# A change to a kernel

A Trainium2 kernel in Tile. Each change is traced through the code before it is run; then its result is given, and at the end why.

## The inputs

From the reference program:

~~~python
kernel_name = 'mk_prb_d1_jaxref_r8_0ee447'
~~~

The reference program's inputs, by name, type and shape:

~~~text
L0_attn_hidden_states: float32 [8, 256, 512]
L0_attn_Wq: float32 [4096, 512]
L0_attn_bq: float32 [4096]
L0_attn_Wk: float32 [1024, 512]
L0_attn_bk: float32 [1024]
L0_attn_Wv: float32 [1024, 512]
L0_attn_bv: float32 [1024]
L0_attn_Wo: float32 [512, 4096]
L0_attn_M: float32 [8, 128, 128]
L0_attn_z: float32 [8, 128]
L0_ffn_w: int8 [512, 512]
L0_ffn_w_scale: float32 [512, 512]
L0_ffn_b: float32 [512]
~~~

## The kernel

This version passes the check below.

~~~python
from contextlib import ExitStack
import concourse.bass as bass
import concourse.tile as tile
from concourse import mybir
from concourse.masks import make_identity
from concourse._compat import with_exitstack
F32 = mybir.dt.float32
F32R = mybir.dt.float32r
I8 = mybir.dt.int8
I32 = mybir.dt.int32
AF = mybir.ActivationFunctionType
ALU = mybir.AluOpType
PSUM = bass.MemoryType.PSUM
P = 128
T = 2048
C = 512
KC = C // P
H = 8
G = 4
D = 128
HD = H * D
NT = T // P
BT = 4
BLK = BT * P
NB = T // BLK
HC = C // 2
ZW = HC + 2
LN_EPS = 1e-5
DEN_EPS = 1e-6
LAG = 3
@with_exitstack
def attn_ffn_kernel(ctx: ExitStack, tc: tile.TileContext, x, wqT, bqT, woT, mT, zT, w8, wscale, b, out):
    nc = tc.nc
    xv = x.rearrange("(p t) c -> p t c", t=NT)
    ov = out.rearrange("(p t) c -> p t c", t=NT)
    const = ctx.enter_context(tc.tile_pool(name="const", bufs=1))
    wts = ctx.enter_context(tc.tile_pool(name="wts", bufs=1))
    stage = ctx.enter_context(tc.tile_pool(name="stage", bufs=3))
    xp = ctx.enter_context(tc.tile_pool(name="xp", bufs=2))
    work = ctx.enter_context(tc.tile_pool(name="work", bufs=2))
    sigp = ctx.enter_context(tc.tile_pool(name="sigp", bufs=LAG + 2))
    accp = ctx.enter_context(tc.tile_pool(name="accp", bufs=9))
    small = ctx.enter_context(tc.tile_pool(name="small", bufs=4))
    psp = ctx.enter_context(tc.tile_pool(name="psp", bufs=2, space=PSUM))
    psq = ctx.enter_context(tc.tile_pool(name="psq", bufs=2, space=PSUM))
    pst = ctx.enter_context(tc.tile_pool(name="pst", bufs=1, space=PSUM))
    pso = ctx.enter_context(tc.tile_pool(name="pso", bufs=1, space=PSUM))
    ident = const.tile([P, P], F32, name="ident")
    make_identity(nc, ident)
    neg_half = const.tile([P, 1], F32, name="neg_half")
    nc.gpsimd.memset(neg_half, -0.5)
    b_b = const.tile([P, C], F32, name="b_b")
    bq = const.tile([P, H], F32, name="bq")
    bq_neg = const.tile([P, H], F32, name="bq_neg")
    bq_one = const.tile([P, H], F32, name="bq_one")
    zt = const.tile([P, H], F32, name="zt")
    wq_hi = wts.tile([P, KC, HD], F32R, name="wq_hi")
    wq_lo = wts.tile([P, KC, HD], F32R, name="wq_lo")
    wd_hi = wts.tile([P, KC, C], F32R, name="wd_hi")
    wd_lo = wts.tile([P, KC, C], F32R, name="wd_lo")
    mw_hi = wts.tile([P, H, 2, ZW], F32R, name="mw_hi")
    mw_lo = wts.tile([P, H, 2, ZW], F32R, name="mw_lo")
    def split(hi, lo, src, eng=None):
        nc.scalar.copy(hi, src)
        (eng or nc.vector).tensor_tensor(lo, src, hi.bitcast(F32), ALU.subtract)
    xbs = {}
    def load_x(blk, cuts=1):
        xb = xp.tile([P, BT, C], F32, tag="x", name=f"x_{blk}")
        n = BT // cuts
        for i in range(0, BT, n):
            nc.sync.dma_start(out=xb[:, i:i + n, :], in_=xv[:, blk * BT + i:blk * BT + i + n, :])
        xbs[blk] = xb
    wo_raw = {}
    def load_wo(h):
        wr = stage.tile([P, G, C], F32, tag="big", name=f"wo_{h}")
        nc.sync.dma_start(out=wr, in_=woT[h])
        wo_raw[h] = wr
    def mw(h):
        wr = wo_raw.pop(h)
        nc.gpsimd.tensor_tensor(wr[:, 0:2, :], wr[:, 0:2, :], wr[:, 2:4, :], ALU.add)
        nc.vector.tensor_tensor(wr[:, 0, :], wr[:, 0, :], wr[:, 1, :], ALU.add)
        pm = pso.tile([P, 2, HC], F32, tag="o", name=f"pm_{h}")
        nc.tensor.matmul(pm.rearrange("p a f -> p (a f)"), lhsT=mt[:, h, :], rhs=wr[:, 0, :], start=True, stop=True)
        split(mw_hi[:, h, :, 0:HC], mw_lo[:, h, :, 0:HC], pm)
    xTs = {}
    accs = {}
    def layernorm(t):
        blk, i = divmod(t, BT)
        if i == 0:
            xTs[blk] = (xp.tile([P, KC, BLK], F32R, tag="xh", name=f"xh_{blk}"),
                        xp.tile([P, KC, BLK], F32R, tag="xl", name=f"xl_{blk}"))
        xt = xbs[blk][:, i, :]
        st = small.tile([P, 6], F32, tag="st", name=f"st_{t}")
        nc.vector.bn_stats(st, xt)
        mv = small.tile([P, 2], F32, tag="mv", name=f"mv_{t}")
        nc.vector.bn_aggr(mv, st)
        ve = small.tile([P, 1], F32, tag="ve", name=f"ve_{t}")
        nc.vector.tensor_scalar(ve, mv[:, 1:2], LN_EPS, None, ALU.add)
        rstd = small.tile([P, 1], F32, tag="rstd", name=f"rstd_{t}")
        nc.gpsimd.tensor_tensor(rstd, ve, neg_half, ALU.pow)
        xn = work.tile([P, C], F32, tag="xn", name=f"xn_{t}")
        nc.vector.tensor_scalar(xn, xt, mv[:, 0:1], rstd, ALU.subtract, ALU.mult)
        tp = pst.tile([P, KC, P], F32, tag="tp", name=f"xtp_{t}")
        for k in range(KC):
            nc.tensor.transpose(tp[:, k, :], xn[:, k * P:(k + 1) * P], ident)
        hi, lo = xTs[blk]
        cols = slice(i * P, (i + 1) * P)
        split(hi[:, :, cols], lo[:, :, cols], tp)
    def residual(t):
        blk, i = divmod(t, BT)
        acc = accp.tile([P, 2, HC], F32, tag="acc", name=f"acc_{t}")
        nc.gpsimd.tensor_tensor(acc.rearrange("p a f -> p (a f)"), xbs[blk][:, i, :], b_b, ALU.add)
        accs[t] = acc
    ops = {}
    def ffn(t, ks):
        blk, i = divmod(t, BT)
        hi, lo = xTs[blk]
        cols = slice(i * P, (i + 1) * P)
        if ks[0] == 0:
            ops[t] = pso.tile([P, 2, HC], F32, tag="o", name=f"ffn_{t}")
        o = ops[t].rearrange("p a f -> p (a f)")
        for k in ks:
            nc.tensor.matmul(o, lhsT=hi[:, k, cols], rhs=wd_hi[:, k, :], start=k == 0, stop=False)
            nc.tensor.matmul(o, lhsT=hi[:, k, cols], rhs=wd_lo[:, k, :], start=False, stop=False)
            nc.tensor.matmul(o, lhsT=lo[:, k, cols], rhs=wd_hi[:, k, :], start=False, stop=k == KC - 1)
        if ks[-1] == KC - 1:
            nc.vector.tensor_tensor(accs[t], ops.pop(t), accs[t], ALU.add)
    qs = {}
    sigs = {}
    def query(blk, h, k):
        hi, lo = xTs[blk]
        cols = slice(h * D, (h + 1) * D)
        if k == 0:
            qs[blk, h] = psq.tile([P, BLK], F32, tag="q", name=f"q_{blk}_{h}")
        q = qs[blk, h]
        nc.tensor.matmul(q, lhsT=wq_hi[:, k, cols], rhs=hi[:, k, :], start=k == 0, stop=False)
        nc.tensor.matmul(q, lhsT=wq_hi[:, k, cols], rhs=lo[:, k, :], start=False, stop=False)
        nc.tensor.matmul(q, lhsT=wq_lo[:, k, cols], rhs=hi[:, k, :], start=False, stop=k == KC - 1)
    def sigma(blk, h):
        q = qs.pop((blk, h))
        e = work.tile([P, BLK], F32, tag="e", name=f"e_{blk}_{h}")
        nc.scalar.activation(e, q, AF.Relu, bias=bq_neg[:, h:h + 1], scale=-1.0)
        nc.scalar.activation(e, e, AF.Exp, scale=-1.0)
        nc.vector.scalar_tensor_tensor(e, q, bq_one[:, h:h + 1], e, ALU.add, ALU.max)
        sh = sigp.tile([P, BLK], F32R, tag="sh", name=f"sh_{blk}_{h}")
        sl = sigp.tile([P, BLK], F32R, tag="sl", name=f"sl_{blk}_{h}")
        split(sh, sl, e, nc.gpsimd)
        sigs[blk, h] = sh, sl
    def output(blk, h, i):
        t = blk * BT + i
        sh, sl = sigs[blk, h]
        cols = slice(i * P, (i + 1) * P)
        o = psp.tile([P, 2, 512], F32, tag="p", name=f"p_{t}_{h}")
        passes = ((sh, mw_hi), (sh, mw_lo), (sl, mw_hi))
        for n, (s, m) in enumerate(passes):
            first, last = n == 0, n == len(passes) - 1
            nc.tensor.matmul(o[:, 0, 0:ZW], lhsT=s[:, cols], rhs=m[:, h, 0, :], start=first, stop=last)
            nc.tensor.matmul(o[:, 1, 0:HC], lhsT=s[:, cols], rhs=m[:, h, 1, 0:HC], start=first, stop=last)
        den = small.tile([P, 1], F32, tag="den", name=f"den_{t}_{h}")
        nc.vector.tensor_scalar(den, o[:, 0, HC:HC + 1], DEN_EPS, None, ALU.add)
        nc.vector.reciprocal(den, den)
        acc = accs[t]
        nc.vector.scalar_tensor_tensor(acc, o[:, :, 0:HC], den, acc, ALU.mult, ALU.add)
        if h == H - 1:
            nc.sync.dma_start(out=ov[:, t, :], in_=acc.rearrange("p a f -> p (a f)"))
    xbs[0] = xp.tile([P, BT, C], F32, tag="x", name="x_0")
    nc.sync.dma_start(out=xbs[0][:, 0, :], in_=xv[:, 0, :])
    w8t = stage.tile([P, KC, C], I8, tag="w8", bufs=1, name="w8t")
    nc.sync.dma_start(out=w8t.bitcast(I32), in_=w8.rearrange("(k p) f -> p k f", p=P))
    wst = stage.tile([P, KC, C], F32, tag="big", name="wst")
    wsv = wscale.rearrange("(k p) f -> p k f", p=P)
    for k in range(KC):
        nc.sync.dma_start(out=wst[:, k, :], in_=wsv[:, k, :])
    for i in range(1, BT):
        nc.sync.dma_start(out=xbs[0][:, i, :], in_=xv[:, i, :])
    nc.sync.dma_start(out=b_b, in_=b.unsqueeze(0).to_broadcast([P, C]))
    nc.sync.dma_start(out=bq, in_=bqT)
    nc.sync.dma_start(out=zt, in_=zT)
    wqv = wqT.rearrange("(k p) f -> p k f", p=P)
    raws = []
    for u in range(2):
        raw = stage.tile([P, KC, 512], F32, tag="big", name=f"wqraw_{u}")
        for j in range(2):
            c0 = 512 * u + 256 * j
            nc.sync.dma_start(out=raw[:, :, 256 * j:256 * j + 256], in_=wqv[:, :, c0:c0 + 256])
        raws.append(raw)
    mt = stage.tile([P, H, D], F32, tag="mt", bufs=1, name="mt")
    nc.sync.dma_start(out=mt, in_=mT)
    layernorm(0)
    for k in range(KC):
        nc.vector.tensor_tensor(wst[:, k, :], w8t[:, k, :], wst[:, k, :], ALU.mult)
        split(wd_hi[:, k, :], wd_lo[:, k, :], wst[:, k, :], nc.gpsimd if k % 2 else None)
    for h in range(3):
        load_wo(h)
    load_x(1)
    for i in range(BT):
        if i:
            layernorm(i)
        residual(i)
        ffn(i, range(KC))
        if i == 1:
            nc.vector.tensor_scalar(bq_neg, bq, -1.0, None, ALU.mult)
            nc.vector.tensor_scalar(bq_one, bq, 1.0, None, ALU.add)
            for n in range(2):
                split(mw_hi[:, :, 0, HC + n], mw_lo[:, :, 0, HC + n], zt)
    for c in range(4):
        u, j = divmod(c, 2)
        c0 = 256 * c
        split(wq_hi[:, :, c0:c0 + 256], wq_lo[:, :, c0:c0 + 256], raws[u][:, :, 256 * j:256 * j + 256], nc.gpsimd if j else None)
    nsteps = NB * H
    ffn_at = {}
    todo = [(t, ks) for t in range(BT, NT) for ks in (range(0, 2), range(2, 4))]
    slots = [s for s in range(H, nsteps + LAG)]
    for n, item in enumerate(todo):
        t = item[0]
        s = max(H * (t // BT), slots[n * len(slots) // len(todo)])
        ffn_at.setdefault(s, []).append(item)
    mw_next = 0
    for s in range(nsteps + LAG):
        blk, h = divmod(s, H)
        pblk, ph = divmod(s - LAG, H)
        if mw_next < H and s >= LAG - 1:
            mw(mw_next)
            if mw_next + 3 < H:
                load_wo(mw_next + 3)
            mw_next += 1
        if s < nsteps and blk + 1 < NB:
            if h == 0 and blk + 2 < NB:
                load_x(blk + 2)
            if h % 2 == 1:
                t = (blk + 1) * BT + h // 2
                layernorm(t)
                residual(t)
        for i in range(BT):
            if s < nsteps:
                query(blk, h, i)
            if s >= LAG:
                output(pblk, ph, i)
        if s < nsteps:
            sigma(blk, h)
        for t, ks in ffn_at.get(s, ()):
            ffn(t, ks)
def kernel(**inputs):
    import numpy as np
    import concourse.bacc as bacc
    from concourse.bass_utils import run_bass_kernel_spmd as run
    pre = "L0_attn_"
    x = np.asarray(inputs[pre + "hidden_states"])
    wq = np.asarray(inputs[pre + "Wq"]).reshape(H, G, D, C)[:, 0]
    bq = np.asarray(inputs[pre + "bq"]).reshape(H, G, D)[:, 0]
    wo = np.asarray(inputs[pre + "Wo"])
    feed = {
        "x": x.reshape(T, C),
        "wqT": wq.reshape(HD, C).T,
        "bqT": bq.reshape(H, D).T,
        "woT": wo.reshape(C, H, G, D).transpose(1, 3, 2, 0),
        "mT": np.asarray(inputs[pre + "M"]).transpose(2, 0, 1),
        "zT": np.asarray(inputs[pre + "z"]).T,
        "w8": np.ascontiguousarray(inputs["L0_ffn_w"]).view(np.int32),
        "wscale": np.asarray(inputs["L0_ffn_w_scale"]),
        "b": np.asarray(inputs["L0_ffn_b"]),
    }
    nc = bacc.Bacc("TRN2", target_bir_lowering=False, num_devices=1)
    arrays, args = {}, []
    for name, a in feed.items():
        a = np.ascontiguousarray(a)
        arrays["in_" + name] = a
        args.append(nc.dram_tensor("in_" + name, a.shape, mybir.dt.from_np(a.dtype), kind="ExternalInput").ap())
    o = nc.dram_tensor("out_0", (T, C), F32, kind="ExternalOutput").ap()
    with tile.TileContext(nc) as tc:
        attn_ffn_kernel(tc, *args, o)
    r = run(nc, [arrays], core_ids=[0])
    return r.results[0]["out_0"].reshape(x.shape)
~~~

## The check

Each version is built for the chip and then run in the instruction-level simulator with its race detector on. The run must end, and the outputs must be finite and agree with the reference within bounds. A version can fail by a data race, a semaphore race, a deadlock, NaN or inf, wrong values, a read of memory that it has not written, or a refusal by the build. The simulator fills memory that was never written with NaN and refuses most reads of bytes that still belong to an earlier tile. Tile gives a tile its slot at its first write; tiles of one tag take their slots in the order in which the code first writes them, while other ready work may be reordered; a deadlock over slots is found when the kernel is built.

## Change 1, to the kernel above

~~~diff
--- before.py
+++ after.py
@@ -28,9 +28,18 @@
 LN_EPS = 1e-5
 DEN_EPS = 1e-6
 LAG = 3
+class InOrder:
+    def __init__(self, tc, engine):
+        self._tc, self._engine = tc, engine
+    def __getattr__(self, name):
+        f = getattr(self._engine, name)
+        def call(*args, **kwargs):
+            return self._tc.keep_in_program_order(f(*args, **kwargs))
+        return call
 @with_exitstack
 def attn_ffn_kernel(ctx: ExitStack, tc: tile.TileContext, x, wqT, bqT, woT, mT, zT, w8, wscale, b, out):
     nc = tc.nc
+    pe, dve, act, pool, sp = (InOrder(tc, e) for e in (nc.tensor, nc.vector, nc.scalar, nc.gpsimd, nc.sync))
     xv = x.rearrange("(p t) c -> p t c", t=NT)
     ov = out.rearrange("(p t) c -> p t c", t=NT)
     const = ctx.enter_context(tc.tile_pool(name="const", bufs=1))
@@ -45,86 +54,128 @@
     psq = ctx.enter_context(tc.tile_pool(name="psq", bufs=2, space=PSUM))
     pst = ctx.enter_context(tc.tile_pool(name="pst", bufs=1, space=PSUM))
     pso = ctx.enter_context(tc.tile_pool(name="pso", bufs=1, space=PSUM))
+    xbs = {}
+    def x_tile(blk):
+        xbs[blk] = xp.tile([P, BT, C], F32, tag="x", name=f"x_{blk}")
+        return xbs[blk]
+    def load_x(blk):
+        sp.dma_start(out=x_tile(blk), in_=xv[:, blk * BT:(blk + 1) * BT, :])
+    wo_raw = {}
+    def load_wo(h):
+        wr = stage.tile([P, G, C], F32, tag="big", name=f"wo_{h}")
+        sp.dma_start(out=wr, in_=woT[h])
+        wo_raw[h] = wr
+    b_b = const.tile([P, C], F32, name="b_b")
+    bq = const.tile([P, H], F32, name="bq")
+    zt = const.tile([P, H], F32, name="zt")
+    w8t = stage.tile([P, KC, C], I8, tag="w8", bufs=1, name="w8t")
+    wst = stage.tile([P, KC, C], F32, tag="big", name="wst")
+    mt = stage.tile([P, H, D], F32, tag="mt", bufs=1, name="mt")
+    wsv = wscale.rearrange("(k p) f -> p k f", p=P)
+    wqv = wqT.rearrange("(k p) f -> p k f", p=P)
+    x0 = x_tile(0)
+    sp.dma_start(out=x0[:, 0, :], in_=xv[:, 0, :])
+    sp.dma_start(out=w8t.bitcast(I32), in_=w8.rearrange("(k p) f -> p k f", p=P))
+    for k in range(KC):
+        sp.dma_start(out=wst[:, k, :], in_=wsv[:, k, :])
+    for i in range(1, BT):
+        sp.dma_start(out=x0[:, i, :], in_=xv[:, i, :])
+    sp.dma_start(out=b_b, in_=b.unsqueeze(0).to_broadcast([P, C]))
+    sp.dma_start(out=bq, in_=bqT)
+    sp.dma_start(out=zt, in_=zT)
+    wq_raw = []
+    for u in range(2):
+        raw = stage.tile([P, KC, 512], F32, tag="big", name=f"wqraw_{u}")
+        for j in range(2):
+            c0 = 512 * u + 256 * j
+            sp.dma_start(out=raw[:, :, 256 * j:256 * j + 256], in_=wqv[:, :, c0:c0 + 256])
+            wq_raw.append(raw[:, :, 256 * j:256 * j + 256])
+    sp.dma_start(out=mt, in_=mT)
+    load_wo(0)
+    load_x(1)
+    load_wo(1)
+    load_wo(2)
     ident = const.tile([P, P], F32, name="ident")
     make_identity(nc, ident)
     neg_half = const.tile([P, 1], F32, name="neg_half")
-    nc.gpsimd.memset(neg_half, -0.5)
-    b_b = const.tile([P, C], F32, name="b_b")
-    bq = const.tile([P, H], F32, name="bq")
+    pool.memset(neg_half, -0.5)
+    den_eps = const.tile([P, 1], F32, name="den_eps")
+    pool.memset(den_eps, DEN_EPS)
     bq_neg = const.tile([P, H], F32, name="bq_neg")
     bq_one = const.tile([P, H], F32, name="bq_one")
-    zt = const.tile([P, H], F32, name="zt")
     wq_hi = wts.tile([P, KC, HD], F32R, name="wq_hi")
     wq_lo = wts.tile([P, KC, HD], F32R, name="wq_lo")
     wd_hi = wts.tile([P, KC, C], F32R, name="wd_hi")
     wd_lo = wts.tile([P, KC, C], F32R, name="wd_lo")
     mw_hi = wts.tile([P, H, 2, ZW], F32R, name="mw_hi")
     mw_lo = wts.tile([P, H, 2, ZW], F32R, name="mw_lo")
-    def split(hi, lo, src, eng=None):
-        nc.scalar.copy(hi, src)
-        (eng or nc.vector).tensor_tensor(lo, src, hi.bitcast(F32), ALU.subtract)
-    xbs = {}
-    def load_x(blk, cuts=1):
-        xb = xp.tile([P, BT, C], F32, tag="x", name=f"x_{blk}")
-        n = BT // cuts
-        for i in range(0, BT, n):
-            nc.sync.dma_start(out=xb[:, i:i + n, :], in_=xv[:, blk * BT + i:blk * BT + i + n, :])
-        xbs[blk] = xb
-    wo_raw = {}
-    def load_wo(h):
-        wr = stage.tile([P, G, C], F32, tag="big", name=f"wo_{h}")
-        nc.sync.dma_start(out=wr, in_=woT[h])
-        wo_raw[h] = wr
-    def mw(h):
+    def split(hi, lo, src, eng=dve):
+        act.copy(hi, src)
+        eng.tensor_tensor(lo, src, hi.bitcast(F32), ALU.subtract)
+    pms = {}
+    def mw_sum(h, eng):
+        wr = wo_raw[h]
+        eng.tensor_tensor(wr[:, 0:2, :], wr[:, 0:2, :], wr[:, 2:4, :], ALU.add)
+        dve.tensor_tensor(wr[:, 0, :], wr[:, 0, :], wr[:, 1, :], ALU.add)
+    def mw_product(h):
         wr = wo_raw.pop(h)
-        nc.gpsimd.tensor_tensor(wr[:, 0:2, :], wr[:, 0:2, :], wr[:, 2:4, :], ALU.add)
-        nc.vector.tensor_tensor(wr[:, 0, :], wr[:, 0, :], wr[:, 1, :], ALU.add)
         pm = pso.tile([P, 2, HC], F32, tag="o", name=f"pm_{h}")
-        nc.tensor.matmul(pm.rearrange("p a f -> p (a f)"), lhsT=mt[:, h, :], rhs=wr[:, 0, :], start=True, stop=True)
-        split(mw_hi[:, h, :, 0:HC], mw_lo[:, h, :, 0:HC], pm)
+        pe.matmul(pm.rearrange("p a f -> p (a f)"), lhsT=mt[:, h, :], rhs=wr[:, 0, :], start=True, stop=True)
+        pms[h] = pm
+    def mw_split(h):
+        split(mw_hi[:, h, :, 0:HC], mw_lo[:, h, :, 0:HC], pms.pop(h))
     xTs = {}
     accs = {}
-    def layernorm(t):
+    ln = {}
+    def ln_stats(t):
+        blk, i = divmod(t, BT)
+        st = small.tile([P, 6], F32, tag="st", name=f"st_{t}")
+        dve.bn_stats(st, xbs[blk][:, i, :])
+        mv = small.tile([P, 2], F32, tag="mv", name=f"mv_{t}")
+        dve.bn_aggr(mv, st)
+        ve = small.tile([P, 1], F32, tag="ve", name=f"ve_{t}")
+        dve.tensor_scalar(ve, mv[:, 1:2], LN_EPS, None, ALU.add)
+        rstd = small.tile([P, 1], F32, tag="rstd", name=f"rstd_{t}")
+        pool.tensor_tensor(rstd, ve, neg_half, ALU.pow)
+        ln[t] = mv, rstd
+    def ln_scale(t):
+        blk, i = divmod(t, BT)
+        mv, rstd = ln[t]
+        xn = work.tile([P, C], F32, tag="xn", name=f"xn_{t}")
+        dve.tensor_scalar(xn, xbs[blk][:, i, :], mv[:, 0:1], rstd, ALU.subtract, ALU.mult)
+        ln[t] = xn
+    def ln_turn(t):
+        xn = ln[t]
+        tp = pst.tile([P, KC, P], F32, tag="tp", name=f"xtp_{t}")
+        for k in range(KC):
+            pe.transpose(tp[:, k, :], xn[:, k * P:(k + 1) * P], ident)
+        ln[t] = tp
+    def ln_split(t):
         blk, i = divmod(t, BT)
         if i == 0:
             xTs[blk] = (xp.tile([P, KC, BLK], F32R, tag="xh", name=f"xh_{blk}"),
                         xp.tile([P, KC, BLK], F32R, tag="xl", name=f"xl_{blk}"))
-        xt = xbs[blk][:, i, :]
-        st = small.tile([P, 6], F32, tag="st", name=f"st_{t}")
-        nc.vector.bn_stats(st, xt)
-        mv = small.tile([P, 2], F32, tag="mv", name=f"mv_{t}")
-        nc.vector.bn_aggr(mv, st)
-        ve = small.tile([P, 1], F32, tag="ve", name=f"ve_{t}")
-        nc.vector.tensor_scalar(ve, mv[:, 1:2], LN_EPS, None, ALU.add)
-        rstd = small.tile([P, 1], F32, tag="rstd", name=f"rstd_{t}")
-        nc.gpsimd.tensor_tensor(rstd, ve, neg_half, ALU.pow)
-        xn = work.tile([P, C], F32, tag="xn", name=f"xn_{t}")
-        nc.vector.tensor_scalar(xn, xt, mv[:, 0:1], rstd, ALU.subtract, ALU.mult)
-        tp = pst.tile([P, KC, P], F32, tag="tp", name=f"xtp_{t}")
-        for k in range(KC):
-            nc.tensor.transpose(tp[:, k, :], xn[:, k * P:(k + 1) * P], ident)
         hi, lo = xTs[blk]
         cols = slice(i * P, (i + 1) * P)
-        split(hi[:, :, cols], lo[:, :, cols], tp)
+        split(hi[:, :, cols], lo[:, :, cols], ln.pop(t))
     def residual(t):
         blk, i = divmod(t, BT)
         acc = accp.tile([P, 2, HC], F32, tag="acc", name=f"acc_{t}")
-        nc.gpsimd.tensor_tensor(acc.rearrange("p a f -> p (a f)"), xbs[blk][:, i, :], b_b, ALU.add)
+        pool.tensor_tensor(acc.rearrange("p a f -> p (a f)"), xbs[blk][:, i, :], b_b, ALU.add)
         accs[t] = acc
-    ops = {}
-    def ffn(t, ks):
+    ffns = {}
+    def ffn(t, k, ps=pso, tag="o"):
         blk, i = divmod(t, BT)
         hi, lo = xTs[blk]
         cols = slice(i * P, (i + 1) * P)
-        if ks[0] == 0:
-            ops[t] = pso.tile([P, 2, HC], F32, tag="o", name=f"ffn_{t}")
-        o = ops[t].rearrange("p a f -> p (a f)")
-        for k in ks:
-            nc.tensor.matmul(o, lhsT=hi[:, k, cols], rhs=wd_hi[:, k, :], start=k == 0, stop=False)
-            nc.tensor.matmul(o, lhsT=hi[:, k, cols], rhs=wd_lo[:, k, :], start=False, stop=False)
-            nc.tensor.matmul(o, lhsT=lo[:, k, cols], rhs=wd_hi[:, k, :], start=False, stop=k == KC - 1)
-        if ks[-1] == KC - 1:
-            nc.vector.tensor_tensor(accs[t], ops.pop(t), accs[t], ALU.add)
+        if k == 0:
+            ffns[t] = ps.tile([P, 2, HC], F32, tag=tag, name=f"ffn_{t}")
+        o = ffns[t].rearrange("p a f -> p (a f)")
+        pe.matmul(o, lhsT=hi[:, k, cols], rhs=wd_hi[:, k, :], start=k == 0, stop=False)
+        pe.matmul(o, lhsT=hi[:, k, cols], rhs=wd_lo[:, k, :], start=False, stop=False)
+        pe.matmul(o, lhsT=lo[:, k, cols], rhs=wd_hi[:, k, :], start=False, stop=k == KC - 1)
+    def ffn_add(t):
+        dve.tensor_tensor(accs[t], ffns.pop(t), accs[t], ALU.add)
     qs = {}
     sigs = {}
     def query(blk, h, k):
@@ -133,19 +184,22 @@
         if k == 0:
             qs[blk, h] = psq.tile([P, BLK], F32, tag="q", name=f"q_{blk}_{h}")
         q = qs[blk, h]
-        nc.tensor.matmul(q, lhsT=wq_hi[:, k, cols], rhs=hi[:, k, :], start=k == 0, stop=False)
-        nc.tensor.matmul(q, lhsT=wq_hi[:, k, cols], rhs=lo[:, k, :], start=False, stop=False)
-        nc.tensor.matmul(q, lhsT=wq_lo[:, k, cols], rhs=hi[:, k, :], start=False, stop=k == KC - 1)
-    def sigma(blk, h):
-        q = qs.pop((blk, h))
+        pe.matmul(q, lhsT=wq_hi[:, k, cols], rhs=hi[:, k, :], start=k == 0, stop=False)
+        pe.matmul(q, lhsT=wq_hi[:, k, cols], rhs=lo[:, k, :], start=False, stop=False)
+        pe.matmul(q, lhsT=wq_lo[:, k, cols], rhs=hi[:, k, :], start=False, stop=k == KC - 1)
+    def sigma_exp(blk, h):
         e = work.tile([P, BLK], F32, tag="e", name=f"e_{blk}_{h}")
-        nc.scalar.activation(e, q, AF.Relu, bias=bq_neg[:, h:h + 1], scale=-1.0)
-        nc.scalar.activation(e, e, AF.Exp, scale=-1.0)
-        nc.vector.scalar_tensor_tensor(e, q, bq_one[:, h:h + 1], e, ALU.add, ALU.max)
+        act.activation(e, qs[blk, h], AF.Relu, bias=bq_neg[:, h:h + 1], scale=-1.0)
+        act.activation(e, e, AF.Exp, scale=-1.0)
+        sigs[blk, h] = e
+    def sigma_max(blk, h):
+        e = sigs[blk, h]
+        dve.scalar_tensor_tensor(e, qs.pop((blk, h)), bq_one[:, h:h + 1], e, ALU.add, ALU.max)
         sh = sigp.tile([P, BLK], F32R, tag="sh", name=f"sh_{blk}_{h}")
         sl = sigp.tile([P, BLK], F32R, tag="sl", name=f"sl_{blk}_{h}")
-        split(sh, sl, e, nc.gpsimd)
+        split(sh, sl, e, pool)
         sigs[blk, h] = sh, sl
+    outs = {}
     def output(blk, h, i):
         t = blk * BT + i
         sh, sl = sigs[blk, h]
@@ -154,92 +208,127 @@
         passes = ((sh, mw_hi), (sh, mw_lo), (sl, mw_hi))
         for n, (s, m) in enumerate(passes):
             first, last = n == 0, n == len(passes) - 1
-            nc.tensor.matmul(o[:, 0, 0:ZW], lhsT=s[:, cols], rhs=m[:, h, 0, :], start=first, stop=last)
-            nc.tensor.matmul(o[:, 1, 0:HC], lhsT=s[:, cols], rhs=m[:, h, 1, 0:HC], start=first, stop=last)
+            pe.matmul(o[:, 0, 0:ZW], lhsT=s[:, cols], rhs=m[:, h, 0, :], start=first, stop=last)
+            pe.matmul(o[:, 1, 0:HC], lhsT=s[:, cols], rhs=m[:, h, 1, 0:HC], start=first, stop=last)
         den = small.tile([P, 1], F32, tag="den", name=f"den_{t}_{h}")
-        nc.vector.tensor_scalar(den, o[:, 0, HC:HC + 1], DEN_EPS, None, ALU.add)
-        nc.vector.reciprocal(den, den)
+        act.activation(den, o[:, 0, HC:HC + 1], AF.Identity, bias=den_eps)
+        outs[t] = o, den
+    def output_add(blk, h, i):
+        t = blk * BT + i
+        o, den = outs.pop(t)
+        dve.reciprocal(den, den)
         acc = accs[t]
-        nc.vector.scalar_tensor_tensor(acc, o[:, :, 0:HC], den, acc, ALU.mult, ALU.add)
+        dve.scalar_tensor_tensor(acc, o[:, :, 0:HC], den, acc, ALU.mult, ALU.add)
         if h == H - 1:
-            nc.sync.dma_start(out=ov[:, t, :], in_=acc.rearrange("p a f -> p (a f)"))
-    xbs[0] = xp.tile([P, BT, C], F32, tag="x", name="x_0")
-    nc.sync.dma_start(out=xbs[0][:, 0, :], in_=xv[:, 0, :])
-    w8t = stage.tile([P, KC, C], I8, tag="w8", bufs=1, name="w8t")
-    nc.sync.dma_start(out=w8t.bitcast(I32), in_=w8.rearrange("(k p) f -> p k f", p=P))
-    wst = stage.tile([P, KC, C], F32, tag="big", name="wst")
-    wsv = wscale.rearrange("(k p) f -> p k f", p=P)
-    for k in range(KC):
-        nc.sync.dma_start(out=wst[:, k, :], in_=wsv[:, k, :])
-    for i in range(1, BT):
-        nc.sync.dma_start(out=xbs[0][:, i, :], in_=xv[:, i, :])
-    nc.sync.dma_start(out=b_b, in_=b.unsqueeze(0).to_broadcast([P, C]))
-    nc.sync.dma_start(out=bq, in_=bqT)
-    nc.sync.dma_start(out=zt, in_=zT)
-    wqv = wqT.rearrange("(k p) f -> p k f", p=P)
-    raws = []
-    for u in range(2):
-        raw = stage.tile([P, KC, 512], F32, tag="big", name=f"wqraw_{u}")
-        for j in range(2):
-            c0 = 512 * u + 256 * j
-            nc.sync.dma_start(out=raw[:, :, 256 * j:256 * j + 256], in_=wqv[:, :, c0:c0 + 256])
-        raws.append(raw)
-    mt = stage.tile([P, H, D], F32, tag="mt", bufs=1, name="mt")
-    nc.sync.dma_start(out=mt, in_=mT)
-    layernorm(0)
-    for k in range(KC):
-        nc.vector.tensor_tensor(wst[:, k, :], w8t[:, k, :], wst[:, k, :], ALU.mult)
-        split(wd_hi[:, k, :], wd_lo[:, k, :], wst[:, k, :], nc.gpsimd if k % 2 else None)
-    for h in range(3):
-        load_wo(h)
-    load_x(1)
-    for i in range(BT):
-        if i:
-            layernorm(i)
-        residual(i)
-        ffn(i, range(KC))
-        if i == 1:
-            nc.vector.tensor_scalar(bq_neg, bq, -1.0, None, ALU.mult)
-            nc.vector.tensor_scalar(bq_one, bq, 1.0, None, ALU.add)
-            for n in range(2):
-                split(mw_hi[:, :, 0, HC + n], mw_lo[:, :, 0, HC + n], zt)
-    for c in range(4):
-        u, j = divmod(c, 2)
-        c0 = 256 * c
-        split(wq_hi[:, :, c0:c0 + 256], wq_lo[:, :, c0:c0 + 256], raws[u][:, :, 256 * j:256 * j + 256], nc.gpsimd if j else None)
+            sp.dma_start(out=ov[:, t, :], in_=acc.rearrange("p a f -> p (a f)"))
+    def wd_scale(k):
+        dve.tensor_tensor(wst[:, k, :], w8t[:, k, :], wst[:, k, :], ALU.mult)
+    def wd_split(k, eng):
+        split(wd_hi[:, k, :], wd_lo[:, k, :], wst[:, k, :], eng)
+    def wq_split(c):
+        cols = slice(256 * c, 256 * c + 256)
+        split(wq_hi[:, :, cols], wq_lo[:, :, cols], wq_raw[c], pool)
+    ln_stats(0)
+    wd_scale(0)
+    ln_scale(0)
+    ln_turn(0)
+    wd_split(0, pool)
+    wd_scale(1)
+    ln_split(0)
+    wd_split(1, dve)
+    ffn(0, 0, psq, "q")
+    wd_scale(2)
+    ffn(0, 1, psq, "q")
+    wd_split(2, pool)
+    wd_scale(3)
+    ffn(0, 2, psq, "q")
+    ln_stats(1)
+    wd_split(3, dve)
+    ffn(0, 3, psq, "q")
+    ln_scale(1)
+    ln_turn(1)
+    ln_stats(2)
+    ln_split(1)
+    residual(0)
+    ln_scale(2)
+    ffn(1, 0, psq, "q")
+    ln_turn(2)
+    ln_stats(3)
+    ln_split(2)
+    for k in range(1, 4):
+        ffn(1, k, psq, "q")
+    ffn_add(0)
+    ln_scale(3)
+    wq_split(0)
+    ffn(2, 0, psq, "q")
+    ln_turn(3)
+    for k in range(1, 4):
+        ffn(2, k, psq, "q")
+    ln_split(3)
+    residual(1)
+    ffn_add(1)
+    wq_split(1)
+    for k in range(4):
+        ffn(3, k, psq, "q")
+    dve.tensor_scalar(bq_neg, bq, -1.0, None, ALU.mult)
+    dve.tensor_scalar(bq_one, bq, 1.0, None, ALU.add)
+    residual(2)
+    ffn_add(2)
+    for n in range(2):
+        split(mw_hi[:, :, 0, HC + n], mw_lo[:, :, 0, HC + n], zt)
+    residual(3)
+    ffn_add(3)
     nsteps = NB * H
-    ffn_at = {}
-    todo = [(t, ks) for t in range(BT, NT) for ks in (range(0, 2), range(2, 4))]
-    slots = [s for s in range(H, nsteps + LAG)]
-    for n, item in enumerate(todo):
-        t = item[0]
-        s = max(H * (t // BT), slots[n * len(slots) // len(todo)])
-        ffn_at.setdefault(s, []).append(item)
-    mw_next = 0
-    for s in range(nsteps + LAG):
+    work_at = {}
+    def at(s, i, f, *args):
+        work_at.setdefault((s, i), []).append((f, args))
+    for c in range(2, 4):
+        at(c - 2, 0, wq_split, c)
+    for h in range(H):
+        s = h + LAG - 1
+        at(s, 0, mw_sum, h, dve if h < 4 else pool)
+        at(s, 1, mw_product, h)
+        at(s, 2, mw_split, h)
+        if h + 3 < H:
+            at(s, 2, load_wo, h + 3)
+    for blk in range(1, NB):
+        if blk > 1:
+            at(H * (blk - 1), 0, load_x, blk)
+        for i in range(BT):
+            t = blk * BT + i
+            s = H * (blk - 1) + 2 * i + 1
+            at(s, 0, ln_stats, t)
+            at(s, 1, ln_scale, t)
+            at(s, 3, ln_turn, t)
+            at(s, 3, ln_split, t)
+            at(s, 3, residual, t)
+    nf = NT - BT
+    span = nsteps + LAG - H
+    for n in range(nf):
+        t = n + BT
+        for k in range(KC):
+            s4 = 4 * H + (4 * n + k) * (4 * span) // (4 * nf)
+            s4 = max(s4, 4 * H * (t // BT) + k)
+            at(s4 // 4, s4 % 4, ffn, t, k)
+        at((s4 + 2) // 4, (s4 + 2) % 4, ffn_add, t)
+    for s in range(nsteps + LAG + 1):
         blk, h = divmod(s, H)
-        pblk, ph = divmod(s - LAG, H)
-        if mw_next < H and s >= LAG - 1:
-            mw(mw_next)
-            if mw_next + 3 < H:
-                load_wo(mw_next + 3)
-            mw_next += 1
-        if s < nsteps and blk + 1 < NB:
-            if h == 0 and blk + 2 < NB:
-                load_x(blk + 2)
-            if h % 2 == 1:
-                t = (blk + 1) * BT + h // 2
-                layernorm(t)
-                residual(t)
+        before = divmod(s - 1, H)
+        late = divmod(s - LAG, H)
         for i in range(BT):
+            if i == 0 and 0 < s <= nsteps:
+                sigma_exp(*before)
             if s < nsteps:
                 query(blk, h, i)
-            if s >= LAG:
-                output(pblk, ph, i)
-        if s < nsteps:
-            sigma(blk, h)
-        for t, ks in ffn_at.get(s, ()):
-            ffn(t, ks)
+            if LAG <= s < nsteps + LAG:
+                output(*late, i)
+            for f, args in work_at.pop((s, i), ()):
+                f(*args)
+            if i == 1 and 0 < s <= nsteps:
+                sigma_max(*before)
+            if LAG <= s < nsteps + LAG:
+                output_add(*late, i)
+    assert not work_at
 def kernel(**inputs):
     import numpy as np
     import concourse.bacc as bacc
~~~

### Trace

1. Hunks in order.
 - Class `InOrder`, and `pe, dve, act, pool, sp` wrapping the five engines: each instruction issued through them goes through `keep_in_program_order`.
 - DMA loads move to the top, all on `sp`. Tags "big" (3 slots), "x" (2), "w8" and "mt" (1 each).
 - `den_eps` [128,1] is new, filled by `pool.memset`.
 - `mw` is cut into `mw_sum`, `mw_product`, `mw_split`; `pm` stays in `pso`, tag "o", one slot.
 - `layernorm` is cut into four parts; `ffn` takes one `k`, with `ffn_add` apart; the first four use `psq`, tag "q".
 - `sigma` is cut in two and moved one step later; `output` gets an ACT write of `den`, with `output_add` apart.
 - A hand-written prologue and a `work_at` table keyed (s, i) replace the old loop.

2. `keep_in_program_order`. Its body is not printed. By its name and the class name, each engine's instructions stay in the order the code writes them. So an instruction waiting for a slot holds every later instruction of its engine. Question for all pools: is the release of each slot written before the first write that needs it?

3. Tag "big" on `sp`. First writes: wst, wqraw_0, wqraw_1, wo_0, wo_1, wo_2, then wo_3 onward. wo_0 needs wst free, after `wd_split(3, dve)`. That needs w8, wst and x_0, all issued earlier on `sp`. `load_x(1)` sits behind wo_0, and block 1 is first read at s=1. wo_1 needs `wq_split(1)`, in the prologue. wo_2 needs `wq_split(3)`, at (1,0), which waits for no later DMA. wo_3 at (2,2) needs `mw_product(0)` at (2,1). No cycle on `sp`.

4. Prologue, tags "q" and "tp". ffn_0 and ffn_1 take the two q slots. `ffn(2, 0, psq, "q")` needs ffn_0 free, and `ffn_add(0)` is written before it, with `residual(0)` earlier still. `ffn(3, 0)` needs `ffn_add(1)`, also before it. q_0_0 needs `ffn_add(2)`, before the loop; q_0_1 needs `ffn_add(3)`. Each `ln_turn` follows the previous `ln_split`, so the one tp slot rotates. Closed.

5. New operands. `act.activation(den, o[:, 0, HC:HC + 1], AF.Identity, bias=den_eps)` reads PSUM and a [128,1] SBUF bias, which the Trainium skill gives as a per-partition operand of ScalarE; `pool.memset(den_eps, DEN_EPS)` writes it first. The column HC of `o` is written by the matmuls with `0:ZW`, ZW = 258. GpSimd operands: `sigma_max` gives pool the SBUF tile `e`, `wq_split` the raw SBUF, `wd_split` wst; the PSUM splits use the default `dve`. No GpSimd operand in PSUM. Legal.

6. Query weights and heads. `wq_split(2)` at (0,0) serves heads 4 and 5, first read at s=4; `wq_split(3)` at (1,0) serves 6 and 7, read at s=6. `mw_split(h)` is at s=h+2 and `output(0,h)` at s=h+3. The z columns are split in the prologue. All before use.

7. Steps of the loop. `sigma_max` for head s-1 is at (s,1); q for s+1 is first written at (s+1,0) and needs q of s-1, so it is free. sh of head s-1 is written at s with five slots, and frees head s-6, last read at step s-3. acc_9 at (11,3) needs acc_0, whose final output is at (10,0). xh_3 at (17,3) needs xh_1, last read by `ffn(7, 3)`: 32 + 15*108//48 = 65, that is (16,1). Those rotate.

8. Tag "o", one slot: `pso = ctx.enter_context(tc.tile_pool(name="pso", bufs=1, space=PSUM))`. Users in the loop: pm_h from `at(s, 1, mw_product, h)` with `s = h + LAG - 1` = h+2, and ffn_t for t ≥ 4.
 - span = 32 + 3 - 8 = 27, 4*span = 108, 4*nf = 48.
 - ffn_4 (n=0): k=0 gives s4 = 32, so (8,0). k=1: 32+2 = 34, (8,2). k=2: 32+4 = 36, (9,0). k=3: 32+6 = 38, (9,2). `ffn_add` at 40, so (10,0). The `max` gives 32+k and changes none.
 - pm_6: h=6, s=8, (8,1). pm_7: (9,1).
 Does pm_6 fall inside the life of ffn_4? Yes: `ffn(4,0)` first writes the slot at (8,0), `mw_product(6)` asks for it at (8,1), and ffn_4 still has nine matmuls and one DVE read to come.

9. Consequence on PE. The order written is: three matmuls of `ffn(4,0)`, the pm_6 matmul, then `ffn(4,1)` at (8,2). The pm_6 matmul cannot get its slot until ffn_4 is released, which needs all accessors, including `ffn(4,1)` to `ffn(4,3)` and `ffn_add(4)`. Those matmuls are behind pm_6 in `pe`'s kept order. Each waits for the other.

10. Could another order save it? The earlier kernel has a similar overlap: `ffn(4, range(0,2))` ends step 8 and `mw(7)` opens step 9. There PE work was free to be reordered, so the later half of ffn_4 could go before the pm_7 matmul. With `pe.matmul` wrapped, that freedom is gone. Nor can pm_6 go ahead of ffn_4: first writes in one tag follow code order, and `pe` order agrees. The work lists confirm the places: (8,0) and (8,1) are separate calls of `work_at.pop((s, i), ())`, run at i=0 and i=1.

11. Remaining places. ffn_5 starts at 32+9 = 41 after the add at 40, and each t advances by 9 with its add at offset 8, so ffn tiles do not overlap one another. The last: `ffn(15,3)` at 32+105 = 137, (34,1), the add at 139, (34,3), written before `output_add` of i=3 there, so the stored acc is complete. `assert not work_at` holds, since the loop reaches s=35. Arithmetic is unchanged, and tile sizes grow by one [128,1].

12. Weighing. Slots of "big", "q", "tp", "x", "xh", "sh" and "acc" close; no unwritten read or illegal operand appears. The single "o" slot does not close: pm_6 is wedged between the k=0 and k=1 groups of ffn_4 on an engine held to program order. This depends on the wrapper doing what its name says, and is then certain on every schedule. The forecast is a slot deadlock, found when the kernel is built.

Verdict before the run: it deadlocks (chance of passing: 4 in 100).

### Result

The version deadlocked.

~~~text
DeadlockException: Deadlock detected!
Tile pm_6_844 (needed by I-845, InstMatmult from kernel.py::37) is waiting for a slot of tag 'o' of pool 'pso' (bufs=1); all of that tag's slots are held by ffn_4_826.
If the tiles on a line above must be live at the same time, raise bufs= for their tag or give some of them another tag.
  line 359, in kernel: with tile.TileContext(nc) as tc:
~~~

## Trying a fix

Step 8 of the trace found this fault and step 9 its cycle: pm_6_844 is the tile of `mw_product(6)`, its waiting matmul is I-845, and holder ffn_4_826 is the unfinished ffn_4. PSUM's eight banks are full, so `pm` should borrow the idle "tp" slot.

~~~diff
--- before.py
+++ after.py
@@ -120,5 +120,5 @@
     def mw_product(h):
         wr = wo_raw.pop(h)
-        pm = pso.tile([P, 2, HC], F32, tag="o", name=f"pm_{h}")
+        pm = pst.tile([P, 2, HC], F32, tag="tp", name=f"pm_{h}")
         pe.matmul(pm.rearrange("p a f -> p (a f)"), lhsT=mt[:, h, :], rhs=wr[:, 0, :], start=True, stop=True)
         pms[h] = pm
~~~

Each `pm` is written at i=1 and last read by `mw_split` at i=2 of steps 2 to 9; `ln_turn` and `ln_split` both run at i=3 of odd steps. So "tp" uses never overlap, and "o" serves only successive ffn tiles. Both shapes take 2 KiB, leaving PSUM at eight banks. The ffn places stay, so xh_3 still follows `ffn(7, 3)`. The remaining risk is a fault the build stopped short of showing. Chance of passing: 88 in 100.

The patched version passed the check.

The pass confirms that pm fits in "tp" and that the check finds no second fault; the patched version was not run on a chip. The patch cures the fault for the check and keeps the change's program order. What it gives up is overlap between pm and the transpose tiles, which now share one slot. Starting ffn_4 after `mw_split(7)` at (9,2) is another place to mend, which no run tested.

## Why change 1 failed

In a one-slot tag, an engine held to program order must be given all its accesses of a tile before its first write of the next tile of that tag. That follows from release after all accessors. In the kernel before the change, `mw(7)` also fell between the halves of ffn_4, but the PE was not held to program order, so likely the second half was issued first.

On a chip. The build stops while the instructions are being ordered, so no program exists and nothing reaches a chip.

The trace in hindsight. The forecast was right. Step 8 decided it, by finding pm_6 inside the life of ffn_4, and step 9 closed the cycle on PE. Both hold. Recounted: 47*108//48 = 105 gives (34,1) for `ffn(15,3)`, as step 11 has it. Steps 2, 9 and 10 rested on the unprinted body of `keep_in_program_order`; the result supports that reading. The slot rotations closed in steps 3, 4 and 7 are borne out by the patched version, which differs only in the pool and tag of pm.

To carry over. When a change holds an engine to program order and spreads a tile's accesses over a timetable, list every user of each tag with its first write and its later accesses on each engine. In a tag of n slots, check that no access of a tile is held, directly or through a wait on another engine, behind the first write of the tile n places later.
